# A change to a kernel

A Trainium2 kernel in raw Bass. Each change is traced through the code before it is run; then its result is given, and at the end why.

## The inputs

The reference program's inputs, by name, type and shape:

~~~text
x: float32 [8, 256, 256]
ctx_1024: float32 [8, 256, 256]
mask_BxS2_bk0: bool [8, 256]
mask_BxS2_ff1: float32 [8, 256]
g_xattn: float32 [2]
g_ffn: float32 [2]
L0_xattn_ln_x_w: float32 [256]
L0_xattn_ln_x_b: float32 [256]
L0_xattn_ln_l_w: float32 [256]
L0_xattn_ln_l_b: float32 [256]
L0_xattn_Wq: float32 [256, 512]
L0_xattn_Wkv: float32 [256, 1024]
L0_xattn_q_scale: float32 [64]
L0_xattn_k_scale: float32 [64]
L0_xattn_Wo: float32 [512, 256]
L0_xattn_ln_o_w: float32 [256]
L0_xattn_ln_o_b: float32 [256]
L0_ffn_Wq: float32 [256, 1024]
L0_ffn_bq: float32 [1024]
L0_ffn_Wk: float32 [256, 1024]
L0_ffn_bk: float32 [1024]
L0_ffn_Wv: float32 [256, 1024]
L0_ffn_bv: float32 [1024]
L0_ffn_Wr: float32 [256, 16]
L0_ffn_br: float32 [16]
L0_ffn_Wo: float32 [256, 256]
L0_ffn_bo: float32 [256]
L1_xattn_wq: float32 [256, 256]
L1_xattn_wk: float32 [256, 256]
L1_xattn_wv: float32 [256, 256]
L1_xattn_ln_gamma: float32 [256]
L1_xattn_ln_beta: float32 [256]
L1_xattn_dense_w: float32 [256, 256]
L1_xattn_dense_b: float32 [256]
L1_ffn_gate_w: float32 [256, 8]
L1_ffn_experts: float32 [8, 256, 256]
~~~

## The kernel

This version passes the check below. Parts that the changes do not touch are left out, as marked.

~~~python
from contextlib import ExitStack
import concourse.bass as bass
from concourse import mybir
F32 = mybir.dt.float32
F16 = mybir.dt.float16
I32 = mybir.dt.int32
U32 = mybir.dt.uint32
U8 = mybir.dt.uint8
ALU = mybir.AluOpType
ACT = mybir.ActivationFunctionType
AX = mybir.AxisListType.X
P = 128
B, S, D = 8, 256, 256
NT = S // P
ND = D // P
HA, DH = 8, 64
INNER = HA * DH
KV = 2 * S
KT = KV // P
UNITS = HA * NT
OFF = 1e30
NH_B, NA_B = 16, 4
ROW_B = 7 * DH + 2
BIAS_B = 11 * DH
HC, DC = 16, 16
HP_C = P // DC
E, M = 8, 32
SINKHORN = 8
class Chain:
    def __init__(self, eng, sem):
        self.eng, self.sem, self.base, self.n = eng, sem, 0, 0
    def step(self, ins):
        self.n += 1
        return ins.then_inc(self.sem, 1)
    def wait(self):
        if isinstance(self.base, int) and self.base + self.n <= 0:
            return
        self.eng.wait_ge(self.sem, self.base + self.n)
    def mark(self):
        self.per, self.n = self.n, 0
# ... lines 41 to 43 left out
def need(eng, sem, value):
    if isinstance(value, int) and value <= 0:
        return
    eng.wait_ge(sem, value)
def build(nc, io, stages=4):
    with ExitStack() as ctx:
        def sb(name, shape, dt=F32):
            return ctx.enter_context(nc.sbuf_tensor(name, shape, dt))
        def sem(name):
            return ctx.enter_context(nc.semaphore(name))
        pe_, dve_, act_, pool_ = nc.tensor, nc.vector, nc.scalar, nc.gpsimd
        banks = [ctx.enter_context(nc.psum_tensor(f"bank{i}", [P, 512], F32)) for i in range(8)]
        def bank16(i):
            return banks[i][:, :].bitcast(F16)
        def heads(ap):
            return ap.rearrange("p (h d) -> p h d", d=DH)
        def across(ap, n):
            return ap.unsqueeze(2).broadcast_to([P, ap.shape[1], n])
# ... lines 62 to 80 left out
        ident = sb("ident", [P, P])
# ... lines 82 to 86 left out
        wq_a = carve([P, ND, INNER], F32, h_flat, taken_h)
        wkv_a = carve([P, ND, 2 * INNER])
# ... lines 89 to 99 left out
        square = carve([P, 2, INNER])
        normed = carve([P, 2, INNER])
        sumsq = sb("sumsq", [P, KT + NT, HA])
        rnorm = sb("rnorm", [P, KT + NT, HA])
        kk16 = carve([P, KT, HA, 2 * DH], F16)
        qq16 = carve([P, NT, HA, 3 * DH], F16)
        kT16 = carve([P, HA, KV], F16)
        qT16 = carve([P, 2, HA, S], F16)
# ... lines 108 to 114 left out
        o_a = carve([P, INNER], F32, h_flat, taken_h)
        oT_a = carve([P, INNER // P, P], F32, h_flat, taken_h)
# ... lines 117 to 216 left out
        a_kq_ps = sem("a_kq_ps"); a_sq = sem("a_sq"); a_ss = sem("a_ss"); a_rn = sem("a_rn"); a_kn = sem("a_kn")
# ... lines 218 to 290 left out
            def rstd(b):
                need(pool, c_var, b + 1)
                ch.step(pool_.tensor_tensor(rstd_c[:, 1, :], mv_c[:, :, 1], eps6[:, 0:6], ALU.add))
                ch.wait()
                ch.step(pool_.tensor_tensor(rstd_c[:, 0, :], rstd_c[:, 1, :], half[:, 0:6], ALU.pow))
                ch.wait()
                ch.step(pool_.tensor_tensor(rstd_c[:, 1, :], rstd_c[:, 0, :], mv_c[:, :, 0], ALU.mult))
                ch.wait()
                pool_.tensor_tensor(rstd_c[:, 1, :], rstd_c[:, 1, :], minus1[:, 0:6], ALU.mult).then_inc(c_rstd, 1)
# ... lines 300 to 304 left out
            def out_rstd(b):
                need(pool, c_yvar, b + 1)
                ch.step(pool_.tensor_tensor(rstd_y[:, 0, :], mv_y[:, :, 1], eps6[:, 0:NT], ALU.add))
                ch.wait()
                pool_.tensor_tensor(rstd_y[:, 1, :], rstd_y[:, 0, :], half[:, 0:NT], ALU.pow).then_inc(c_yrstd, 1)
            def residual(b):
                need(pool, c_yg, b + 1)
                ch.step(pool_.tensor_tensor(y_c[:, :, :], y_c[:, :, :],
                                            gated_rows[:, 1:2, :].broadcast_to([P, NT, D]), ALU.add))
                ch.wait()
                pool.sem_inc(held_pool, 1)
                xt = x_all[:, bass.ds(NT * b, NT), :]
                pool_.tensor_tensor(xt, xt, y_c[:, :, :], ALU.add).then_inc(c_x, 1)
# ... lines 318 to 347 left out
            def hold(semaphore, value):
                dve.wait_ge(semaphore, value)
                if not isinstance(value, int):
                    dve.sem_inc(held, 1)
# ... lines 352 to 373 left out
            def residual(b):
                need(dve, b_wo_ps, b + 1)
                xt = x_all[:, bass.ds(NT * b, NT), :]
                dve_.scalar_tensor_tensor(xt, banks[7][:, :].rearrange("p (t n) -> p t n", n=D), gates[:, 2:3], xt,
                                          ALU.mult, ALU.add).then_inc(b_x, 1)
            def attend(b, par, first=False):
                def low(j):
                    need(dve, b_hi, NA_B * b + j + 1)
                    w, bank = head_w[:, par, j, :], banks[j % 2]
                    dve_.scalar_tensor_tensor(q_low[:, j, :], bank[:, 0:S], w[:, BIAS_B:BIAS_B + 1], q_high[:, j, :],
                                              ALU.add, ALU.subtract)
                    kl = k_both[DH:P, j, :]
                    dve_.scalar_tensor_tensor(kl, bank[DH:P, S:2 * S], w[DH:P, BIAS_B + 1:BIAS_B + 2], kl,
                                              ALU.add, ALU.subtract).then_inc(b_lo, 1)
                def maximum(j):
                    need(dve, b_s_ps, NA_B * b + j + 1)
                    dve_.tensor_reduce(negmax_b[:, j, :], banks[2 + j % 2][:, :].rearrange("p (t n) -> p t n", n=S),
                                       AX, ALU.max, negate=True).then_inc(b_max, 1)
                def copy_pT(j):
                    need(dve, b_pT_ps, NA_B * b + j + 1)
                    need(dve, b_pv, NA_B * b + j - 1)
                    dve_.tensor_copy(probsT[:, j % 2, :], banks[4 + j % 2][:, :]).then_inc(b_pT[0], 1)
# ... lines 396 to 514 left out
            def out_stats(b):
                need(dve, c_y_ps, b + 1)
                need(dve, c_x, b)
                ch.step(dve_.tensor_tensor(y_c[:, :, :], banks[5][:, :].rearrange("p (t n) -> p t n", n=D),
                                           norm_rows[:, 2:3, :].broadcast_to([P, NT, D]), ALU.add))
                ch.wait()
                for t in range(NT):
                    ch.step(dve_.bn_stats(stat_y[:, t, :], y_c[:, t, :]))
                hold(dve_steps, ch.base + ch.n)
                for t in range(NT):
                    last = dve_.bn_aggr(mv_y[:, t, :], stat_y[:, t, :])
                last.then_inc(c_yvar, 1)
            def out_norm(b):
                need(dve, c_yrstd, b + 1)
                for t in range(NT):
                    ch.step(dve_.tensor_scalar(y_c[:, t, :], y_c[:, t, :], mv_y[:, t, 0:1], rstd_y[:, 1, t:t + 1],
                                               ALU.subtract, ALU.mult))
                ch.wait()
                dve_.tensor_tensor(y_c[:, :, :], y_c[:, :, :], gated_rows[:, 0:1, :].broadcast_to([P, NT, D]),
                                   ALU.mult).then_inc(c_yg, 1)
# ... lines 535 to 649 left out
                dve_.scalar_tensor_tensor(xt, banks[2 + b % 2][:, :].rearrange("p (t n) -> p t n", n=D), gates[:, 3:4],
                                          xt, ALU.mult, ALU.add).then_inc(e_x, 1)
        def act_late(act, copy_hT):
            copy_hT(B - 1, B - 1, 1, sums=True)
            def copy_oT(b):
                need(act, b_oT_ps, b + 1)
                act_.activation(oT_b[:, :, :], banks[6][:, :].rearrange("p (k n) -> p k n", n=S), ACT.Copy)\
                    .then_inc(b_oT, 1)
            def attend(b, par, first=False):
                def high(j):
                    need(act, b_qk_ps, NA_B * b + j + 1)
                    w, bank = head_w[:, par, j, :], banks[j % 2]
                    act_.activation(q_high[:, j, :], bank[:, 0:S], ACT.Identity, bias=w[:, BIAS_B:BIAS_B + 1])
                    act_.activation(k_both[:, j, :], bank[:, S:2 * S], ACT.Identity,
                                    bias=w[:, BIAS_B + 1:BIAS_B + 2]).then_inc(b_hi, 1)
                def exps(j):
                    need(act, b_max, NA_B * b + j + 1)
                    need(act, b_pT_ps, NA_B * b + j - 1)
                    for t in range(NT):
                        last = act_.activation(probs[:, j % 2, S * t:S * t + S], banks[2 + j % 2][:, S * t:S * t + S],
                                               ACT.Exp, bias=negmax_b[:, j, t:t + 1], scale=1.0,
                                               accum_out=rowsum_b[:, t, j:j + 1])
                    last.then_inc(b_ex, 1)
                def copy_pT(j):
                    need(act, b_pT_ps, NA_B * b + j + 1)
                    need(act, b_pv, NA_B * b + j - 1)
                    act_.activation(probsT[:, j % 2, :], banks[4 + j % 2][:, :], ACT.Copy).then_inc(b_pT[1], 1)
# ... lines 677 to 748 left out
            for b in range(B):
                act.wait_ge(e_xg_ps, b + 1)
                act_.activation(xgT[:, :, :, b, :], banks[b % 2][:, :].rearrange("p (a e m) -> p a e m", a=ND, m=M),
                                ACT.Copy).then_inc(e_xg, 1)
            for e in range(1, E, 2):
                act.wait_ge(e_yT_ps, e + 1)
                act_.activation(yT[:, :, :, e, :], banks[4 + e % 4][:, :].rearrange("p (a b m) -> p a b m", a=ND, m=M),
                                ACT.Copy).then_inc(e_yT[1], 1)
            for b in range(B):
                act.wait_ge(e_y_ps, b + 1)
# ... lines 759 to 763 left out
                                           ACT.Copy, scale=slot_cols[:, 1, g:g + 1])
                last.then_inc(e_y, 1)
        def pe_late(pe, transposes_h):
            transposes_h(B - 1, 1)
            pe.wait_ge(n_hT, B)
            pe.wait_ge(b_in, 16 * 7)
            for k in range(ND):
# ... lines 771 to 774 left out
            def transposes_o(b):
                need(pe, b_on, b + 1)
                for k in range(ND):
                    for t in range(NT):
                        last = pe_.transpose(banks[6][:, S * k + P * t:S * k + P * t + P],
                                             o_b[:, t, P * k:P * k + P], ident[:, :])
                last.then_inc(b_oT_ps, 1)
            def out_project(b):
                need(pe, b_oT, b + 1)
                for t in range(NT):
                    for k in range(ND):
                        last = pe_.matmul(banks[7][:, D * t:D * t + D], oT_b[:, k, P * t:P * t + P], wo_b[:, k, :],
                                          start=k == 0, stop=k == ND - 1)
                last.then_inc(b_wo_ps, 1)
# ... lines 789 to 802 left out
                def scores_of(j):
                    need(pe, b_lo, NA_B * b + j + 1)
                    need(pe, b_ex, NA_B * b + j - 1)
                    for t in range(NT):
                        for v, q in enumerate((q_high, q_low)):
                            last = pe_.matmul(banks[2 + j % 2][:, S * t:S * t + S], q[:, j, P * t:P * t + P],
                                              k_both[:, j, :], start=v == 0, stop=v == 1)
                    last.then_inc(b_s_ps, 1)
# ... lines 811 to 818 left out
                def values(j):
                    need(pe, b_pT[j % 2], NA_B // 2 * b + j // 2 + 1)
                    if j == 0:
                        need(pe, b_v, b + 1)
                        need(pe, b_x, b)
                    for t in range(NT):
                        for k in range(NT):
                            at = D * t + DH * j
                            last = pe_.matmul(banks[7][:, at:at + DH],
                                              probsT[:, j % 2, S * k + P * t:S * k + P * t + P],
                                              v_b[:, k, DH * j:DH * j + DH], start=k == 0, stop=k == NT - 1)
                    last.then_inc(b_pv, 1)
# ... lines 831 to 924 left out
            def out_project(b):
                need(pe, c_aT, b + 1)
                for t in range(NT):
                    for k in range(ND):
                        last = pe_.matmul(banks[5][:, D * t:D * t + D], attT_c[:, k, P * t:P * t + P],
                                          dense_c[:, k, :], start=k == 0, stop=k == ND - 1)
                last.then_inc(c_y_ps, 1)
# ... lines 932 to 1088 left out
        def _(pool):
# ... lines 1090 to 1135 left out
            def norms(b, i):
                need(pool, a_ss, 6 * b + i + 1)
                pool_.tensor_tensor(rnorm[:, i, :], sumsq[:, i, :], half[:, 0:HA], ALU.pow).then_inc(a_rn, 1)
            def low(b, i):
                need(pool, a_hi, 6 * b + i + 1)
                dst = kk16[:, i, :, :] if i < KT else qq16[:, i - KT, :, :]
                pool_.tensor_tensor(dst[:, :, DH:2 * DH], heads(normed[:, i % 2, :]), dst[:, :, 0:DH],
                                    ALU.subtract).then_inc(a_lo, 1)
            def out_rstd(b, qt):
                need(pool, a_ovar, NT * b + qt + 1)
                ch.step(pool_.tensor_tensor(rstd_o[:, 0:1], mv_o[:, 1:2], eps5[:, 0:1], ALU.add))
                ch.wait()
                pool_.tensor_tensor(rstd_o[:, 1:2], rstd_o[:, 0:1], half[:, 0:1], ALU.pow).then_inc(a_orstd, 1)
            def residual(b, qt):
                need(pool, a_y, NT * b + qt + 1)
                ch.step(pool_.tensor_tensor(y_a[:, :], y_a[:, :], ln_o[:, 0, :], ALU.mult))
                ch.wait()
                ch.step(pool_.tensor_tensor(y_a[:, :], y_a[:, :], ln_o[:, 1, :], ALU.add))
                ch.wait()
                pool.sem_inc(held_pool, 1)
                xt = x_all[:, NT * b + qt, :]
                pool_.tensor_tensor(xt, xt, y_a[:, :], ALU.add).then_inc(a_x, 1)
# ... lines 1158 to 1160 left out
                ch.wait()
                pool_.tensor_tensor(rstd_n[:, 1, :], rstd_n[:, 0, :], half[:, 0:NT], ALU.pow).then_inc(n_rstd, 1)
            def batch(b, first=False, last=False):
                for i in range(KT + NT + 1):
                    if i < KT + NT:
                        norms(b, i)
                    if i:
                        low(b, i - 1)
                    if i == 2 and not first:
                        out_rstd(b - 1, 1)
                if not first:
                    residual(b - 1, 1)
                if not last:
                    rstd(b + 1)
                if not first:
                    token_rstd(b - 1)
                out_rstd(b, 0)
                residual(b, 0)
            rstd(0)
            pool.wait_ge(small_in, SMALL * 16)
            pool.wait_ge(gates_ready, 1)
            ch.step(pool_.tensor_scalar(ln_o[:, :, :], ln_o[:, :, :], gates[:, 0:1], 1.0, ALU.mult, ALU.mult))
            batch(0, first=True)
            fore, per = ch.n, 13
            with pool.Fori(1, B - 1) as b:
                ch.base, ch.n = fore + per * (b - 1), 0
                batch(b)
                assert ch.n == per
            ch.leave(fore + per * (B - 2))
            batch(B - 1, last=True)
            out_rstd(B - 1, 1)
# ... lines 1192 to 1195 left out
        def _(dve):
            ch = Chain(dve, dve_steps)
            ch.step(dve_.memset(mask_row[:, :], 0.0))
            def hold(semaphore, value):
                if isinstance(value, int) and value <= 0:
                    return
                dve.wait_ge(semaphore, value)
                if not isinstance(value, int):
                    dve.sem_inc(held, 1)
# ... lines 1205 to 1220 left out
            def stats(b):
                for t in range(KT):
                    ch.step(dve_.bn_stats(stat_a[:, t, :], token_tile(b, t)))
                hold(dve_steps, ch.base + ch.n)
                hold(a_xn, b)
                for t in range(KT):
                    last = dve_.bn_aggr(mv_a[:, t, :], stat_a[:, t, :])
                last.then_inc(a_var, 1)
            def norm(b):
                need(dve, a_rstd, b + 1)
                need(dve, a_xT_ps, ND * b)
                for t in range(KT):
                    last = dve_.tensor_scalar(xn_a[:, t, :], token_tile(b, t), mv_a[:, t, 0:1], rstd_a[:, t:t + 1],
                                              ALU.subtract, ALU.mult)
                last.then_inc(a_xn, 1)
            def head_sums(b, i):
                need(dve, a_sq, 6 * b + i + 1)
                ch.step(dve_.tensor_reduce(sumsq[:, i, :], heads(square[:, i % 2, :]), AX, ALU.add))
                ch.wait()
                dve_.tensor_scalar(sumsq[:, i, :], sumsq[:, i, :], 1e-24, None, ALU.max).then_inc(a_ss, 1)
            def unit_norm(b, i):
                need(dve, a_rn, 6 * b + i + 1)
                need(dve, a_lo, 6 * b + i - 1)
                n = heads(normed[:, i % 2, :])
                ins = dve_.tensor_tensor(n, heads(banks[i][:, :]), across(rnorm[:, i, :], DH), ALU.mult)
                if i >= KT:
                    ch.step(ins)
                    ch.wait()
                    ins = dve_.tensor_tensor(n, n, qk_scale[:, 0:1, :].broadcast_to([P, HA, DH]), ALU.mult)
                ins.then_inc(a_kn, 1)
            def transposed(b, j):
                need(dve, a_kqT_ps, 8 * b + j + 1)
                if j < KT:
                    dst, src = kT16[:, :, P * j:P * j + P], j
                else:
                    qt, v = divmod(j - KT, 2)
                    dst, src = qT16[:, v, :, P * qt:P * qt + P], (4 + v if qt == 0 else v)
                dve_.tensor_copy(dst, bank16(src).rearrange("p (h n) -> p h n", h=HA)).then_inc(a_kqT, 1)
            def maximum(b, u):
                need(dve, a_ex, UNITS * b + u - 1)
                hold(a_s_ps, UNITS * b + u + 1)
                dve_.tensor_tensor_reduce(out=scores[:, u % 2, :], in0=banks[2 + u % 2][:, :], in1=mask_row[:, :],
                                          scale=-8.0, scalar=3e38, op0=ALU.add, op1=ALU.min,
                                          accum_out=negmax[:, u:u + 1]).then_inc(a_max, 1)
            def copy_pT(b, u):
                need(dve, a_pT_ps, UNITS * b + u + 1)
                need(dve, a_pv, UNITS * b + u - 1)
                dve_.tensor_copy(probsT[:, u % 2, :], banks[4 + u % 2][:, :]).then_inc(a_pT[0], 1)
            def divide(b, qt):
                need(dve, a_pv, UNITS * b + HA * (qt + 1))
                ch.step(dve_.reciprocal(recip_a[:, :], rowsum[:, HA * qt:HA * qt + HA]))
                ch.wait()
                need(dve, a_oT_ps, NT * b + qt)
                dve_.tensor_tensor(heads(o_a[:, :]), heads(banks[6 + qt][:, :]), across(recip_a[:, :], DH),
                                   ALU.mult).then_inc(a_on, 1)
            def out_stats(b, qt):
                need(dve, a_wo_ps, NT * b + qt + 1)
                ch.step(dve_.bn_stats(stat_o[:, :], banks[1 + 4 * qt][:, 0:D]))
                hold(dve_steps, ch.base + ch.n)
                dve_.bn_aggr(mv_o[:, :], stat_o[:, :]).then_inc(a_ovar, 1)
            def out_norm(b, qt):
                need(dve, a_orstd, NT * b + qt + 1)
                need(dve, a_x, NT * b + qt)
                dve_.tensor_scalar(y_a[:, :], banks[1 + 4 * qt][:, 0:D], mv_o[:, 0:1], rstd_o[:, 1:2], ALU.subtract,
                                   ALU.mult).then_inc(a_y, 1)
            def batch(b, first=False, last=False):
                if not first:
                    divide(b - 1, 1)
                n = KT + NT
                for i in range(n + 1):
                    if i < n:
                        head_sums(b, i)
                    if i:
                        unit_norm(b, i - 1)
                    if i == 2 and not first:
                        out_stats(b - 1, 1)
                    if i == 3 and not first:
                        out_norm(b - 1, 1)
                    if i > n - 2:
                        transposed(b, 2 * (i - n) + 2)
                        transposed(b, 2 * (i - n) + 3)
                ch.step(dve_.tensor_scalar(mask_row[:, 0:S], mask8[:, b, :], OFF, -OFF, ALU.mult, ALU.add))
                transposed(b, KT)
                transposed(b, KT + 1)
                hold(dve_steps, ch.base + ch.n)
                maximum(b, 0)
                maximum(b, 1)
                for u in range(UNITS):
                    if u + 2 < UNITS:
                        maximum(b, u + 2)
                    if u % 2 == 0:
                        copy_pT(b, u)
                    if u == 1:
                        transposed(b, KT + 2)
                        transposed(b, KT + 3)
                    if u == 2 and not last:
                        stats(b + 1)
                    if u == HA - 2 and not last:
                        norm(b + 1)
                    if u == 4 and not first:
                        hold(a_x, NT * b)
                        token_stats(b - 1)
                    if u == HA - 1 and not first:
                        token_norm(b - 1, b - 1)
                    if u == HA:
                        divide(b, 0)
                    if u == HA + 4:
                        out_stats(b, 0)
                    if u == HA + 5:
                        out_norm(b, 0)
            dve.wait_ge(c_in[0], 16)
            dve.wait_ge(x_in[0], 16)
            stats(0)
            norm(0)
            dve.wait_ge(small_in, SMALL * 16)
            ch.step(dve_.tensor_tensor(qk_scale[:, 0, :], qk_scale[:, 0, :], qk_scale[:, 1, :], ALU.mult))
            for i in range(1, 4):
                dve.wait_ge(c_in[i], 16)
                dve.wait_ge(x_in[i], 16)
            batch(0, first=True)
# ... lines 1341 to 1353 left out
        def _(act):
# ... lines 1355 to 1363 left out
            for dst, src in small:
                act.dma_start(dst, src).then_inc(small_in, 16)
            def copy_xT(b):
                for dt in range(ND):
                    need(act, a_xT_ps, ND * b + dt + 1)
                    for part in range(2):
                        w, c = ln_cols[:, 2 * part, dt:dt + 1], ln_cols[:, 2 * part + 1, dt:dt + 1]
                        cut = slice(S * part, S * part + S)
                        last = act_.activation(xT_a[:, dt, cut], banks[dt][:, cut], ACT.Identity, bias=c, scale=w)
                    last.then_inc(a_xT, 1)
            def squares(b, i):
                need(act, a_kq_ps, 6 * b + i + 1)
                need(act, a_ss, 6 * b + i - 1)
                act_.activation(square[:, i % 2, :], banks[i][:, :], ACT.Square).then_inc(a_sq, 1)
            def high(b, i):
                need(act, a_kn, 6 * b + i + 1)
                n = heads(normed[:, i % 2, :])
                if i < KT:
                    act_.activation(kk16[:, i, :, 0:DH], n, ACT.Copy).then_inc(a_hi, 1)
                else:
                    q = qq16[:, i - KT, :, :]
                    act_.activation(q[:, :, 0:DH], n, ACT.Copy)
                    act_.activation(q[:, :, 2 * DH:3 * DH], n, ACT.Copy).then_inc(a_hi, 1)
            def copy_hT(b, g, bank, sums=False, keep=False):
                loop = not isinstance(b, int)
                if keep:
                    act.wait_ge(n_h, g + 1)
                    if loop:
                        act.sem_inc(held_act, 1)
                    act_.activation(h_all[:, bass.ds(NT * b, NT), :], h_cur[:, :, :], ACT.Copy)
                act.wait_ge(n_ps, g + 1)
                if loop:
                    act.sem_inc(held_act, 1)
                for dt in range(ND):
                    extra = dict(accum_out=h_sum[:, dt, bass.ds(b, 1)]) if sums else {}
                    last = act_.activation(hT_all[:, bass.ds(b, 1), dt, :], banks[bank][:, S * dt:S * dt + S].unsqueeze(1),
                                           ACT.Copy, **extra)
                last.then_inc(n_hT, 1)
            def copy_v(b, t):
                need(act, a_v_ps, KT * b + t + 1)
                act_.activation(v_a[:, t, :], banks[6 + t % 2][:, :], ACT.Copy).then_inc(a_v, 1)
            def exps(b, u):
                need(act, a_max, UNITS * b + u + 1)
                need(act, a_pT_ps, UNITS * b + u - 1)
                act_.activation(probs[:, u % 2, :], scores[:, u % 2, :], ACT.Exp, bias=negmax[:, u:u + 1], scale=-1.0,
                                accum_out=rowsum[:, u:u + 1]).then_inc(a_ex, 1)
            def copy_pT(b, u):
                need(act, a_pT_ps, UNITS * b + u + 1)
                need(act, a_pv, UNITS * b + u - 1)
                act_.activation(probsT[:, u % 2, :], banks[4 + u % 2][:, :], ACT.Copy).then_inc(a_pT[1], 1)
            def copy_oT(b, qt):
                need(act, a_oT_ps, NT * b + qt + 1)
                need(act, a_wo_ps, NT * b + qt)
                act_.activation(oT_a[:, :, :], banks[4 * qt][:, :].rearrange("p (k n) -> p k n", n=P), ACT.Copy)\
                    .then_inc(a_oT, 1)
            def batch(b, first=False, last=False):
                n = KT + NT
                for i in range(n + 2):
                    if i < n:
                        squares(b, i)
                    if i == 1 and not first:
                        copy_oT(b - 1, 1)
                    if i > 1:
                        high(b, i - 2)
                    if i >= n - 1:
                        copy_v(b, i - n + 1)
                copy_v(b, KT - 1)
                exps(b, 0)
                for u in range(UNITS):
                    if u + 1 < UNITS:
                        exps(b, u + 1)
                    if u % 2:
                        copy_pT(b, u)
                    if u == HA + 1 and not first:
                        copy_hT(b - 1, b - 1, 1, sums=True)
                    if u == HA + 2:
                        copy_oT(b, 0)
                if not last:
                    copy_xT(b + 1)
            act.wait_ge(cols_in, 16)
            copy_xT(0)
            act.wait_ge(small_in, SMALL * 16)
            act_.activation(gates[:, :], gates[:, :], ACT.Tanh).then_inc(gates_ready, 1)
            batch(0, first=True)
            with act.Fori(1, B - 1) as b:
                batch(b)
            batch(B - 1, last=True)
# ... lines 1451 to 1454 left out
        def _(pe):
            def transposes_x(b):
                need(pe, a_xn, b + 1)
                need(pe, a_oT, NT * (b - 1) + 1)
                need(pe, a_y, NT * (b - 1) + 1)
                for dt in range(ND):
                    for t in range(KT):
                        last = pe_.transpose(banks[dt][:, P * t:P * t + P], xn_a[:, t, P * dt:P * dt + P],
                                             ident[:, :])
                    last.then_inc(a_xT_ps, 1)
            def transposes_h(g, bank):
                need(pe, n_h, g + 1)
                for dt in range(ND):
                    for t in range(NT):
                        last = pe_.transpose(banks[bank][:, S * dt + P * t:S * dt + P * t + P],
                                             h_cur[:, t, P * dt:P * dt + P], ident[:, :])
                last.then_inc(n_ps, 1)
            def project(bank, t, w, done):
                for k in range(ND):
                    last = pe_.matmul(banks[bank][:, :], xT_a[:, k, P * t:P * t + P], w[:, k, :], start=k == 0,
                                      stop=k == ND - 1)
                last.then_inc(done, 1)
            def project_kq(b, i):
                if i == 0:
                    need(pe, a_xT, ND * b + ND)
                if i == 2:
                    need(pe, a_max, UNITS * b)
                if i == 4:
                    need(pe, a_oT, NT * b)
                if i == 5:
                    need(pe, a_y, NT * b)
                if i < KT:
                    project(i, i, wkv_a[:, :, 0:INNER], a_kq_ps)
                else:
                    project(i, i - KT + NT, wq_a, a_kq_ps)
            def project_v(b, t):
                need(pe, a_v, KT * b + t - 1)
                project(6 + t % 2, t, wkv_a[:, :, INNER:], a_v_ps)
            def transposes_kq(b, j):
                if j < KT:
                    need(pe, a_lo, 6 * b + j + 1)
                    dst, src = bank16(j), kk16[:, j, :, :]
                else:
                    qt, v = divmod(j - KT, 2)
                    need(pe, a_lo, 6 * b + KT + qt + 1)
                    if j == KT + 1:
                        need(pe, a_kn, 6 * b + KT + NT)
                    if qt == 1:
                        need(pe, a_kqT, 8 * b + v + 1)
                    dst, src = bank16(4 + v if qt == 0 else v), qq16[:, qt, :, DH * v:DH * v + 2 * DH]
                for h in range(HA):
                    last = pe_.transpose(dst[:, P * h:P * h + P], src[:, h, :], ident16[:, :])
                last.then_inc(a_kqT_ps, 1)
            def scores_of(b, u):
                qt, h = divmod(u, HA)
                if u == 0:
                    need(pe, a_kqT, 8 * b + KT + 2)
                if u == HA:
                    need(pe, a_kqT, 8 * b + 8)
                if u >= 2:
                    need(pe, a_max, UNITS * b + u - 1)
                for v in range(2):
                    last = pe_.matmul(banks[2 + u % 2][:, :], qT16[:, v, h, P * qt:P * qt + P], kT16[:, h, :],
                                      start=v == 0, stop=v == 1)
                last.then_inc(a_s_ps, 1)
            def transposes_p(b, u):
                need(pe, a_ex, UNITS * b + u + 1)
                if u >= 2:
                    need(pe, a_pT[u % 2], UNITS // 2 * b + u // 2)
                for kt in range(KT):
                    last = pe_.transpose(banks[4 + u % 2][:, P * kt:P * kt + P], probs[:, u % 2, P * kt:P * kt + P],
                                         ident[:, :])
                last.then_inc(a_pT_ps, 1)
            def values(b, u):
                qt, h = divmod(u, HA)
                need(pe, a_pT[u % 2], UNITS // 2 * b + u // 2 + 1)
                if u == 0:
                    need(pe, a_v, KT * b + KT)
                for kt in range(KT):
                    last = pe_.matmul(banks[6 + qt][:, DH * h:DH * h + DH], probsT[:, u % 2, P * kt:P * kt + P],
                                      v_a[:, kt, DH * h:DH * h + DH], start=kt == 0, stop=kt == KT - 1)
                last.then_inc(a_pv, 1)
            def transposes_o(b, qt):
                need(pe, a_on, NT * b + qt + 1)
                for k in range(INNER // P):
                    last = pe_.transpose(banks[4 * qt][:, P * k:P * k + P], o_a[:, P * k:P * k + P], ident[:, :])
                last.then_inc(a_oT_ps, 1)
            def out_project(b, qt):
                need(pe, a_oT, NT * b + qt + 1)
                need(pe, a_y, NT * b + qt)
                for k in range(INNER // P):
                    last = pe_.matmul(banks[1 + 4 * qt][:, 0:D], oT_a[:, k, :], wo_a[:, k, :], start=k == 0,
                                      stop=k == INNER // P - 1)
                last.then_inc(a_wo_ps, 1)
            def batch(b, first=False, last=False):
                for i in range(KT + NT):
                    if first and i == KT:
                        pe.wait_ge(wq_in, 16)
                    project_kq(b, i)
                    if i == 0 and not first:
                        transposes_o(b - 1, 1)
                    if i == 1 and not first:
                        out_project(b - 1, 1)
                if first:
                    pe.wait_ge(wv_in, 16)
                project_v(b, 0)
                project_v(b, 1)
                transposes_kq(b, 0)
                transposes_kq(b, 1)
                project_v(b, 2)
                transposes_kq(b, 2)
                transposes_kq(b, 3)
                project_v(b, 3)
                transposes_kq(b, KT)
                transposes_kq(b, KT + 1)
                scores_of(b, 0)
                scores_of(b, 1)
                for u in range(UNITS):
                    if u + 2 < UNITS:
                        scores_of(b, u + 2)
                    transposes_p(b, u)
                    if u == 1:
                        transposes_kq(b, KT + 2)
                        transposes_kq(b, KT + 3)
                    if u:
                        values(b, u - 1)
                    if u == HA and not first:
                        transposes_h(b - 1, 1)
                    if u == HA + 1:
                        transposes_o(b, 0)
                    if u == HA + 3:
                        if first:
                            pe.wait_ge(w2_in, 16)
                        else:
                            need(pe, n_hT, b)
                        out_project(b, 0)
                    if u == UNITS - 2 and not last:
                        transposes_x(b + 1)
                values(b, UNITS - 1)
            pe.wait_ge(ident_ready, 1)
            transposes_x(0)
            pe.wait_ge(wk_in, 16)
            batch(0, first=True)
            with pe.Fori(1, B - 1) as b:
                batch(b)
            batch(B - 1, last=True)
            transposes_o(B - 1, 1)
            out_project(B - 1, 1)
            if stages > 1:
                pe_late(pe, transposes_h)
SMALL = 7
def kernel(**inputs):
# ... lines 1607 to 1620 left out
    for name, value in laid.items():
        a = np.ascontiguousarray(value)
        arrays[f"in_{name}"] = a
        io[name] = nc.dram_tensor(f"in_{name}", a.shape, mybir.dt.from_np(a.dtype), kind="ExternalInput").ap()
    io["out"] = nc.dram_tensor("out_0", (B, S, D), F32, kind="ExternalOutput").ap()
# ... lines 1626 to 1628 left out
~~~

## The check

Each version is built for the chip and then run in the instruction-level simulator with its race detector on. The run must end, and the outputs must be finite and agree with the reference within bounds. A version can fail by a data race, a semaphore race, a deadlock, NaN or inf, wrong values, a read of memory that it has not written, or a refusal by the build. The simulator fills memory that was never written with NaN and refuses most reads of bytes that still belong to an earlier tile. The race detector takes semaphore waits and drains, with what follows from them, as order. Queue order serves between TensorE's matmuls and transposes, except in the row-tile case below; on another engine it does not order a compute instruction's write after an earlier compute instruction's read, whatever the distance. It also counts as data races, when nothing orders them, two engines on one PSUM bank and 32-partition quadrant, reads included; two matmuls from different row tiles of one tiling mode into one bank and quadrant; and two Pool instructions in which different Q7 cores both read or both write the same 16 partitions, the cores being counted from each operand's start partition. A wait on an engine's compute instruction covers its earlier compute instructions. Most reads of SBUF or PSUM bytes last written under another tensor's name are refused, padding included.

## Change 1, to the kernel above

~~~diff
--- before.py
+++ after.py
@@ -18,6 +18,8 @@
 KV = 2 * S
 KT = KV // P
 UNITS = HA * NT
+KQ_BANK = (0, 1, 0, 1, 0, 0)
+KQ_UNIT = (1, 3, 5, 7, 9, 13)
 OFF = 1e30
 NH_B, NA_B = 16, 4
 ROW_B = 7 * DH + 2
@@ -650,7 +652,7 @@
                 dve_.scalar_tensor_tensor(xt, banks[2 + b % 2][:, :].rearrange("p (t n) -> p t n", n=D), gates[:, 3:4],
                                           xt, ALU.mult, ALU.add).then_inc(e_x, 1)
         def act_late(act, copy_hT):
-            copy_hT(B - 1, B - 1, 1, sums=True)
+            copy_hT(B - 1, B - 1, 0, sums=True)
             def copy_oT(b):
                 need(act, b_oT_ps, b + 1)
                 act_.activation(oT_b[:, :, :], banks[6][:, :].rearrange("p (k n) -> p k n", n=S), ACT.Copy)\
@@ -764,7 +766,7 @@
                                            ACT.Copy, scale=slot_cols[:, 1, g:g + 1])
                 last.then_inc(e_y, 1)
         def pe_late(pe, transposes_h):
-            transposes_h(B - 1, 1)
+            transposes_h(B - 1, 0)
             pe.wait_ge(n_hT, B)
             pe.wait_ge(b_in, 16 * 7)
             for k in range(ND):
@@ -1161,22 +1163,29 @@
                 ch.wait()
                 pool_.tensor_tensor(rstd_n[:, 1, :], rstd_n[:, 0, :], half[:, 0:NT], ALU.pow).then_inc(n_rstd, 1)
             def batch(b, first=False, last=False):
-                for i in range(KT + NT + 1):
-                    if i < KT + NT:
-                        norms(b, i)
-                    if i:
-                        low(b, i - 1)
-                    if i == 2 and not first:
-                        out_rstd(b - 1, 1)
-                if not first:
-                    residual(b - 1, 1)
                 if not last:
                     rstd(b + 1)
                 if not first:
+                    out_rstd(b - 1, 1)
+                    residual(b - 1, 1)
                     token_rstd(b - 1)
+                if not last:
+                    norms(b + 1, 0)
+                    for i in range(1, KT + 1):
+                        norms(b + 1, i)
+                        low(b + 1, i - 1)
+                    low(b + 1, KT)
                 out_rstd(b, 0)
+                if not last:
+                    norms(b + 1, KT + 1)
+                    low(b + 1, KT + 1)
                 residual(b, 0)
             rstd(0)
+            for i in range(KT + NT + 1):
+                if i < KT + NT:
+                    norms(0, i)
+                if i:
+                    low(0, i - 1)
             pool.wait_ge(small_in, SMALL * 16)
             pool.wait_ge(gates_ready, 1)
             ch.step(pool_.tensor_scalar(ln_o[:, :, :], ln_o[:, :, :], gates[:, 0:1], 1.0, ALU.mult, ALU.mult))
@@ -1185,7 +1194,7 @@
             with pool.Fori(1, B - 1) as b:
                 ch.base, ch.n = fore + per * (b - 1), 0
                 batch(b)
-                assert ch.n == per
+                assert ch.n == per, ch.n
             ch.leave(fore + per * (B - 2))
             batch(B - 1, last=True)
             out_rstd(B - 1, 1)
@@ -1242,7 +1251,7 @@
                 need(dve, a_rn, 6 * b + i + 1)
                 need(dve, a_lo, 6 * b + i - 1)
                 n = heads(normed[:, i % 2, :])
-                ins = dve_.tensor_tensor(n, heads(banks[i][:, :]), across(rnorm[:, i, :], DH), ALU.mult)
+                ins = dve_.tensor_tensor(n, heads(banks[KQ_BANK[i]][:, :]), across(rnorm[:, i, :], DH), ALU.mult)
                 if i >= KT:
                     ch.step(ins)
                     ch.wait()
@@ -1250,12 +1259,9 @@
                 ins.then_inc(a_kn, 1)
             def transposed(b, j):
                 need(dve, a_kqT_ps, 8 * b + j + 1)
-                if j < KT:
-                    dst, src = kT16[:, :, P * j:P * j + P], j
-                else:
-                    qt, v = divmod(j - KT, 2)
-                    dst, src = qT16[:, v, :, P * qt:P * qt + P], (4 + v if qt == 0 else v)
-                dve_.tensor_copy(dst, bank16(src).rearrange("p (h n) -> p h n", h=HA)).then_inc(a_kqT, 1)
+                qt, v = divmod(j - KT, 2)
+                dst = kT16[:, :, P * j:P * j + P] if j < KT else qT16[:, v, :, P * qt:P * qt + P]
+                dve_.tensor_copy(dst, bank16(j % 4).rearrange("p (h n) -> p h n", h=HA)).then_inc(a_kqT, 1)
             def maximum(b, u):
                 need(dve, a_ex, UNITS * b + u - 1)
                 hold(a_s_ps, UNITS * b + u + 1)
@@ -1286,22 +1292,17 @@
             def batch(b, first=False, last=False):
                 if not first:
                     divide(b - 1, 1)
-                n = KT + NT
-                for i in range(n + 1):
-                    if i < n:
-                        head_sums(b, i)
-                    if i:
-                        unit_norm(b, i - 1)
-                    if i == 2 and not first:
+                if not last:
+                    stats(b + 1)
+                for j in range(8):
+                    transposed(b, j)
+                    if j == 3 and not first:
                         out_stats(b - 1, 1)
-                    if i == 3 and not first:
+                    if j == 4 and not first:
                         out_norm(b - 1, 1)
-                    if i > n - 2:
-                        transposed(b, 2 * (i - n) + 2)
-                        transposed(b, 2 * (i - n) + 3)
+                    if j == 5 and not last:
+                        norm(b + 1)
                 ch.step(dve_.tensor_scalar(mask_row[:, 0:S], mask8[:, b, :], OFF, -OFF, ALU.mult, ALU.add))
-                transposed(b, KT)
-                transposed(b, KT + 1)
                 hold(dve_steps, ch.base + ch.n)
                 maximum(b, 0)
                 maximum(b, 1)
@@ -1310,30 +1311,34 @@
                         maximum(b, u + 2)
                     if u % 2 == 0:
                         copy_pT(b, u)
-                    if u == 1:
-                        transposed(b, KT + 2)
-                        transposed(b, KT + 3)
-                    if u == 2 and not last:
-                        stats(b + 1)
-                    if u == HA - 2 and not last:
-                        norm(b + 1)
-                    if u == 4 and not first:
+                    if u == 1 and not first:
                         hold(a_x, NT * b)
                         token_stats(b - 1)
-                    if u == HA - 1 and not first:
+                    if u == 3 and not first:
                         token_norm(b - 1, b - 1)
-                    if u == HA:
+                    for i in range(KT + NT):
+                        if u == KQ_UNIT[i] + 2 and not last:
+                            head_sums(b + 1, i)
+                        if u == KQ_UNIT[i] + 3 and not last:
+                            unit_norm(b + 1, i)
+                    if u == HA + 1:
                         divide(b, 0)
-                    if u == HA + 4:
+                    if u == UNITS - 1:
                         out_stats(b, 0)
-                    if u == HA + 5:
-                        out_norm(b, 0)
+                out_norm(b, 0)
+                if not last:
+                    unit_norm(b + 1, KT + NT - 1)
             dve.wait_ge(c_in[0], 16)
             dve.wait_ge(x_in[0], 16)
             stats(0)
             norm(0)
             dve.wait_ge(small_in, SMALL * 16)
             ch.step(dve_.tensor_tensor(qk_scale[:, 0, :], qk_scale[:, 0, :], qk_scale[:, 1, :], ALU.mult))
+            for i in range(KT + NT + 1):
+                if i < KT + NT:
+                    head_sums(0, i)
+                if i:
+                    unit_norm(0, i - 1)
             for i in range(1, 4):
                 dve.wait_ge(c_in[i], 16)
                 dve.wait_ge(x_in[i], 16)
@@ -1374,7 +1379,7 @@
             def squares(b, i):
                 need(act, a_kq_ps, 6 * b + i + 1)
                 need(act, a_ss, 6 * b + i - 1)
-                act_.activation(square[:, i % 2, :], banks[i][:, :], ACT.Square).then_inc(a_sq, 1)
+                act_.activation(square[:, i % 2, :], banks[KQ_BANK[i]][:, :], ACT.Square).then_inc(a_sq, 1)
             def high(b, i):
                 need(act, a_kn, 6 * b + i + 1)
                 n = heads(normed[:, i % 2, :])
@@ -1414,36 +1419,43 @@
             def copy_oT(b, qt):
                 need(act, a_oT_ps, NT * b + qt + 1)
                 need(act, a_wo_ps, NT * b + qt)
-                act_.activation(oT_a[:, :, :], banks[4 * qt][:, :].rearrange("p (k n) -> p k n", n=P), ACT.Copy)\
+                act_.activation(oT_a[:, :, :], banks[1 + 3 * qt][:, :].rearrange("p (k n) -> p k n", n=P), ACT.Copy)\
                     .then_inc(a_oT, 1)
             def batch(b, first=False, last=False):
-                n = KT + NT
-                for i in range(n + 2):
-                    if i < n:
-                        squares(b, i)
-                    if i == 1 and not first:
-                        copy_oT(b - 1, 1)
-                    if i > 1:
-                        high(b, i - 2)
-                    if i >= n - 1:
-                        copy_v(b, i - n + 1)
-                copy_v(b, KT - 1)
+                copy_v(b, 0)
+                if not first:
+                    copy_oT(b - 1, 1)
+                for t in range(1, KT):
+                    copy_v(b, t)
+                if not last:
+                    copy_xT(b + 1)
                 exps(b, 0)
                 for u in range(UNITS):
                     if u + 1 < UNITS:
                         exps(b, u + 1)
                     if u % 2:
                         copy_pT(b, u)
-                    if u == HA + 1 and not first:
-                        copy_hT(b - 1, b - 1, 1, sums=True)
-                    if u == HA + 2:
+                    for i in range(KT + NT):
+                        if u == KQ_UNIT[i] + 1 and not last:
+                            squares(b + 1, i)
+                        if u == KQ_UNIT[i] + 3 and not last:
+                            high(b + 1, i)
+                    if u == HA + 4:
                         copy_oT(b, 0)
+                if not first:
+                    copy_hT(b - 1, b - 1, 5, sums=True)
                 if not last:
-                    copy_xT(b + 1)
+                    high(b + 1, KT + NT - 1)
             act.wait_ge(cols_in, 16)
             copy_xT(0)
             act.wait_ge(small_in, SMALL * 16)
             act_.activation(gates[:, :], gates[:, :], ACT.Tanh).then_inc(gates_ready, 1)
+            n = KT + NT
+            for i in range(n + 2):
+                if i < n:
+                    squares(0, i)
+                if i > 1:
+                    high(0, i - 2)
             batch(0, first=True)
             with act.Fori(1, B - 1) as b:
                 batch(b)
@@ -1455,8 +1467,7 @@
         def _(pe):
             def transposes_x(b):
                 need(pe, a_xn, b + 1)
-                need(pe, a_oT, NT * (b - 1) + 1)
-                need(pe, a_y, NT * (b - 1) + 1)
+                need(pe, a_kqT, 8 * b - 2)
                 for dt in range(ND):
                     for t in range(KT):
                         last = pe_.transpose(banks[dt][:, P * t:P * t + P], xn_a[:, t, P * dt:P * dt + P],
@@ -1477,39 +1488,34 @@
             def project_kq(b, i):
                 if i == 0:
                     need(pe, a_xT, ND * b + ND)
-                if i == 2:
-                    need(pe, a_max, UNITS * b)
-                if i == 4:
-                    need(pe, a_oT, NT * b)
-                if i == 5:
-                    need(pe, a_y, NT * b)
+                else:
+                    before = max((k for k in range(i) if KQ_BANK[k] == KQ_BANK[i]), default=-1)
+                    if before >= 0:
+                        need(pe, a_kn, 6 * b + before + 1)
                 if i < KT:
-                    project(i, i, wkv_a[:, :, 0:INNER], a_kq_ps)
+                    project(KQ_BANK[i], i, wkv_a[:, :, 0:INNER], a_kq_ps)
                 else:
-                    project(i, i - KT + NT, wq_a, a_kq_ps)
+                    project(KQ_BANK[i], i - KT + NT, wq_a, a_kq_ps)
             def project_v(b, t):
                 need(pe, a_v, KT * b + t - 1)
                 project(6 + t % 2, t, wkv_a[:, :, INNER:], a_v_ps)
             def transposes_kq(b, j):
-                if j < KT:
-                    need(pe, a_lo, 6 * b + j + 1)
-                    dst, src = bank16(j), kk16[:, j, :, :]
-                else:
-                    qt, v = divmod(j - KT, 2)
-                    need(pe, a_lo, 6 * b + KT + qt + 1)
-                    if j == KT + 1:
-                        need(pe, a_kn, 6 * b + KT + NT)
-                    if qt == 1:
-                        need(pe, a_kqT, 8 * b + v + 1)
-                    dst, src = bank16(4 + v if qt == 0 else v), qq16[:, qt, :, DH * v:DH * v + 2 * DH]
+                qt, v = divmod(j - KT, 2)
+                need(pe, a_lo, 6 * b + (j if j < KT else KT + qt) + 1)
+                if j == 0:
+                    need(pe, a_kn, 6 * b + KT + NT)
+                if j == 1:
+                    need(pe, a_y, NT * (b - 1) + 1)
+                if j >= 4:
+                    need(pe, a_kqT, 8 * b + j - 3)
+                dst = bank16(j % 4)
+                src = kk16[:, j, :, :] if j < KT else qq16[:, qt, :, DH * v:DH * v + 2 * DH]
                 for h in range(HA):
                     last = pe_.transpose(dst[:, P * h:P * h + P], src[:, h, :], ident16[:, :])
                 last.then_inc(a_kqT_ps, 1)
             def scores_of(b, u):
                 qt, h = divmod(u, HA)
                 if u == 0:
-                    need(pe, a_kqT, 8 * b + KT + 2)
-                if u == HA:
                     need(pe, a_kqT, 8 * b + 8)
                 if u >= 2:
                     need(pe, a_max, UNITS * b + u - 1)
@@ -1521,6 +1527,8 @@
                 need(pe, a_ex, UNITS * b + u + 1)
                 if u >= 2:
                     need(pe, a_pT[u % 2], UNITS // 2 * b + u // 2)
+                if u == 1:
+                    need(pe, a_y, NT * b)
                 for kt in range(KT):
                     last = pe_.transpose(banks[4 + u % 2][:, P * kt:P * kt + P], probs[:, u % 2, P * kt:P * kt + P],
                                          ident[:, :])
@@ -1537,7 +1545,7 @@
             def transposes_o(b, qt):
                 need(pe, a_on, NT * b + qt + 1)
                 for k in range(INNER // P):
-                    last = pe_.transpose(banks[4 * qt][:, P * k:P * k + P], o_a[:, P * k:P * k + P], ident[:, :])
+                    last = pe_.transpose(banks[1 + 3 * qt][:, P * k:P * k + P], o_a[:, P * k:P * k + P], ident[:, :])
                 last.then_inc(a_oT_ps, 1)
             def out_project(b, qt):
                 need(pe, a_oT, NT * b + qt + 1)
@@ -1547,57 +1555,59 @@
                                       stop=k == INNER // P - 1)
                 last.then_inc(a_wo_ps, 1)
             def batch(b, first=False, last=False):
-                for i in range(KT + NT):
-                    if first and i == KT:
-                        pe.wait_ge(wq_in, 16)
-                    project_kq(b, i)
-                    if i == 0 and not first:
-                        transposes_o(b - 1, 1)
-                    if i == 1 and not first:
-                        out_project(b - 1, 1)
                 if first:
                     pe.wait_ge(wv_in, 16)
                 project_v(b, 0)
+                transposes_kq(b, 0)
+                if not first:
+                    transposes_o(b - 1, 1)
                 project_v(b, 1)
-                transposes_kq(b, 0)
                 transposes_kq(b, 1)
+                transposes_kq(b, 2)
+                if not first:
+                    need(pe, n_hT, b - 1)
+                    out_project(b - 1, 1)
+                transposes_kq(b, 3)
                 project_v(b, 2)
-                transposes_kq(b, 2)
-                transposes_kq(b, 3)
+                transposes_kq(b, 4)
+                transposes_kq(b, 5)
                 project_v(b, 3)
-                transposes_kq(b, KT)
-                transposes_kq(b, KT + 1)
+                transposes_kq(b, 6)
+                transposes_kq(b, 7)
+                if not last:
+                    transposes_x(b + 1)
                 scores_of(b, 0)
                 scores_of(b, 1)
                 for u in range(UNITS):
                     if u + 2 < UNITS:
                         scores_of(b, u + 2)
                     transposes_p(b, u)
-                    if u == 1:
-                        transposes_kq(b, KT + 2)
-                        transposes_kq(b, KT + 3)
+                    if u == HA + 3:
+                        if not last:
+                            need(pe, a_kn, 6 * b + 6 + KT)
+                        transposes_o(b, 0)
+                    if u == HA + 5:
+                        if first:
+                            pe.wait_ge(w2_in, 16)
+                        out_project(b, 0)
+                    if u in KQ_UNIT and not last:
+                        project_kq(b + 1, KQ_UNIT.index(u))
                     if u:
                         values(b, u - 1)
-                    if u == HA and not first:
-                        transposes_h(b - 1, 1)
-                    if u == HA + 1:
-                        transposes_o(b, 0)
-                    if u == HA + 3:
-                        if first:
-                            pe.wait_ge(w2_in, 16)
-                        else:
-                            need(pe, n_hT, b)
-                        out_project(b, 0)
-                    if u == UNITS - 2 and not last:
-                        transposes_x(b + 1)
                 values(b, UNITS - 1)
+                if not first:
+                    transposes_h(b - 1, 5)
             pe.wait_ge(ident_ready, 1)
             transposes_x(0)
             pe.wait_ge(wk_in, 16)
+            pe.wait_ge(wq_in, 16)
+            for i in range(KT + NT):
+                project_kq(0, i)
             batch(0, first=True)
             with pe.Fori(1, B - 1) as b:
                 batch(b)
             batch(B - 1, last=True)
+            need(pe, n_hT, B - 1)
             transposes_o(B - 1, 1)
             out_project(B - 1, 1)
             if stages > 1:
~~~

### Trace

1. The hunks, in the diff's order.
   - Constants: adds `KQ_BANK = (0, 1, 0, 1, 0, 0)` and `KQ_UNIT = (1, 3, 5, 7, 9, 13)`.
   - `act_late` / `pe_late`: the last h transposes and their copy move from bank 1 to bank 0.
   - Pool `batch`: `norms`/`low` of batch b+1 run inside batch b, with a prologue loop for batch 0. The assert gains a message.
   - DVE `unit_norm`: reads `banks[KQ_BANK[i]]`. `transposed` reads `bank16(j % 4)`.
   - DVE `batch`: the `head_sums`/`unit_norm` of b+1 are spread over the units. `stats`, `norm`, `out_*`, `token_*` and `divide` move. A prologue loop for batch 0 is added.
   - ACT: `squares` reads `KQ_BANK[i]`, `copy_oT` uses bank `1 + 3 * qt`, `copy_hT` uses bank 5, `copy_xT(b + 1)` moves forward, and a prologue is added.
   - PE: `transposes_x` waits on `a_kqT`. `project_kq` gets waits on `a_kn`. `transposes_kq` uses banks 0 to 3. Waits on `a_y` and `n_hT` move, as does the order in `batch`. A prologue projects batch 0.

2. Build side. Pool's loop still calls two `out_rstd` (1 step each), two `residual` (2 each), one `rstd(b + 1)` and one `token_rstd`. These are the calls of the old loop, so `ch.n == per` holds at 13. `norms` and `low` take no chain step. On DVE the loop still has six `head_sums` and two stepped `unit_norm`, one `stats`, two `divide` and two `out_stats`. The step total is thus the same; the lines that set the DVE base are left out. Every new index is in range, and no tensor is added.

3. Steady-state banks in PE for a middle batch, b = 3. `transposes_kq(3, 0)` writes bank 0 and waits for `a_kn` 24, the last reader of the projection i = 5. `transposes_kq(3, 1)` writes bank 1 and waits for `a_y` 5, which is `out_norm(2, 0)`. Banks 2 and 3 held scores of batch 2. `values(2, 15)` waits for `a_pT`, which lies behind `a_ex` and `a_max`, so those reads are finished. `j >= 4` waits for `a_kqT` 24 + j - 3, the reader of the same bank. These close.

4. `transposes_x(4)` writes banks 0 and 1 after `need(pe, a_kqT, 8 * b - 2)` = 30, which is `transposed(3, 5)`, the last reader of bank 1; j = 4 covers bank 0. `project_kq(4, 0)` waits for `a_xT` 10, both copies. `project_kq(4, 1)` in bank 1 follows on that wait. `transposes_o(3, 0)` in bank 1 at u = 11 waits for `a_kn` 6·3 + 6 + 4 = 28, which is `unit_norm(4, 3)`, the last reader there. These close as well.

5. Progress of the projections in the loop. For i = 5, `before` is the largest k < 5 with bank 0, that is 4, so PE at u = 13 waits for `a_kn` 6(b+1) + 5. DVE issues `unit_norm(b + 1, 4)` at u = 9 + 3 = 12 and `head_sums(b + 1, 5)` at u = 13 + 2 = 15. The release comes before the dependent. The loop order has no cycle at this point.

6. The prologue uses another order. PE runs `for i in range(KT + NT): project_kq(0, i)`. The waits by hand, from `need(pe, a_kn, 6 * b + before + 1)`:
   - i = 0: `a_xT` 2. i = 1: bank 1, `before` = -1, no wait.
   - i = 2: bank 0, `before` = 0, `a_kn` 1.
   - i = 3: bank 1, `before` = 1, `a_kn` 2.
   - i = 4: bank 0, `before` = 2, `a_kn` 3.
   - i = 5: bank 0, `before` = 4, `a_kn` 5.

7. DVE's prologue is `head_sums(0, i)` and then `unit_norm(0, i - 1)`. The same trips:
   - i = 0: `head_sums` 0, needs `a_sq` 1.
   - i = 1: `head_sums` 1, `unit_norm` 0, `a_kn` 1.
   - i = 2: `head_sums` 2 needs projection 2, which needs `a_kn` 1: present. Then `a_kn` 2.
   - i = 3: needs `a_kn` 2: present. Then `a_kn` 3.
   - i = 4: needs `a_kn` 3: present. Then `unit_norm(0, 3)` gives `a_kn` 4.
   - i = 5: `head_sums(0, 5)` starts with `need(dve, a_sq, 6)`.

8. Can `a_sq` reach 6? Only `squares(0, 5)` gives the sixth increment, after `need(act, a_kq_ps, 6)`. The sixth `a_kq_ps` comes from `project_kq(0, 5)`, which waits for `a_kn` 5. `a_kn` stands at 4; its fifth increment belongs to `unit_norm(0, 4)`, placed on DVE after `head_sums(0, 5)`. DVE waits on ACT, ACT on PE, and PE on DVE's later instruction.

9. Could the count be off by one? `unit_norm` increments `a_kn` once per call; for i >= KT its first instruction only takes `ch.step`, which increments `dve_steps`. `project` increments once on `last`, and `squares` once. No other printed line increments `a_kn`. The old code gave each i its own bank and had no `a_kn` wait in `project_kq`, so its same DVE order could not close this cycle.

10. Does an earlier stop exist on ACT or Pool? `high(0, 0)` follows `squares(0, 2)`, which needs `a_kn` 1, and `unit_norm(0, 0)` needs no `a_lo`. `unit_norm(0, 2)` needs `a_lo` 1, from `high(0, 0)` at i = 2. `unit_norm(0, 3)` needs `a_lo` 2, from `high(0, 1)` at i = 3. All are reached before trip 5. Pool then waits in `norms(0, 5)` for `a_ss` 6, a further victim.

11. Does a race come first? Bank 0 is rewritten by i = 2 after `a_kn` 1. That increment lies behind `a_rn`, `a_ss` and `a_sq`, so both the ACT read and the DVE read are ordered. The same holds for i = 3 and 4. `rnorm` uses `half`, which `rstd(0)` already uses. `qk_scale` is written by a chain step that the chain waits in `head_sums` cover before `unit_norm(0, 4)`. No race shows before the stop.

12. Forecast: PE at `project_kq(0, 5)`, ACT at `squares(0, 5)` and DVE at `head_sums(0, 5)` wait on each other before batch 0 starts. The cycle holds on every schedule, since it consists of program order on each queue and single-increment counts. The rest of the change traced clean where printed. A deadlock should be met first.

Verdict before the run: it deadlocks (chance of passing: 2 in 100).

### Result

The version deadlocked.

~~~text
DeadlockException: Deadlock detected!
simulate(): machine quiescent with 27 timeline(s) still parked — deadlock:
  Core 0: ACT waits for PE, PE waits for DVE, DVE waits for ACT.
  The program has branches, so an instruction said to be still to come may never run.
  Core 0: ACT is stuck at I-
~~~

## Trying a fix

Steps 6 to 8 found it: the message's ring, ACT on PE, PE on DVE and DVE on ACT, matches `squares(0, 5)`, `project_kq(0, 5)` and `head_sums(0, 5)`. The repair must let DVE issue `unit_norm(0, 4)` before `head_sums(0, 5)`, keeping the two shared banks. The message is cut before its instruction's name.

~~~diff
--- before.py
+++ after.py
@@ -1336,8 +1336,8 @@
             ch.step(dve_.tensor_tensor(qk_scale[:, 0, :], qk_scale[:, 0, :], qk_scale[:, 1, :], ALU.mult))
             for i in range(KT + NT + 1):
+                if i:
+                    unit_norm(0, i - 1)
                 if i < KT + NT:
                     head_sums(0, i)
-                if i:
-                    unit_norm(0, i - 1)
             for i in range(1, 4):
                 dve.wait_ge(c_in[i], 16)
~~~

`unit_norm(0, 4)` now needs `norms(0, 4)` and `a_lo` 3, both reachable before projection 5. Its increment makes `a_kn` 5, so PE, then ACT, then `head_sums(0, 5)` can proceed. Pool's one-trip lag still works, and the calls and chain total are unchanged. The middle batches also seem free of cycles. The remaining risk is a race or count fault that the early stop hid, above all in left-out lines on bank use or shared buffers. Chance of passing: 77 in 100.

The patched version passed the check.

The run confirms that the swap removes the stop and that no later fault shows in the check; the patched version was not run on a chip. The patch cures the cycle and keeps the whole change. It orders more than the fault needs: only the pair at i = 5 was blocked, yet `head_sums(0, 1)` to `head_sums(0, 4)` now also queue behind the preceding `unit_norm`.

## Why change 1 failed

The rule comes from the code: a wait cannot be met by an increment that stands, in program order, behind an instruction which itself depends on that wait. Before the change each projection had its own bank and `project_kq` had no wait on `a_kn`, so the same DVE order was harmless.

A chip would hang too (not run); the Trainium skill's "Debugging Trainium Hangs" lists unsatisfiable semaphore waits as a cause of hangs.

The trace in hindsight. Steps 6 to 8 decided it, and the patched version's pass bears them out.

One side claim was false. Step 10 has Pool wait in `norms(0, 5)` for `a_ss` 6, but Pool stops earlier, in `low(0, 3)`: it needs `a_hi` 4, and `high(0, 3)` is queued behind the blocked `squares(0, 5)`. Pool is a victim either way, so the verdict stands. Step 2 equates the step totals partly through `rstd` and `token_rstd` calls whose bodies are wholly or partly left out. Step 11 leans on Pool's `rstd(0)` for `half`, but the body of that `rstd` and the write of `half` are in left-out lines.

The trace named no second fault, and the patched version's pass settles those doubts for the check.

To carry over. When a change makes PSUM banks shared and adds a reuse wait, run the prologue's order apart from the loop's: for each two successive projections in one bank, check that the consumer's queue issues the instruction that releases the first before anything that needs the second.
